# A change to a kernel

A Trainium2 kernel in raw Bass. Each change is traced through the code before it is run; then its result is given, and at the end why.

## The inputs

From the reference program:

~~~python
kernel_name = 'mk_flamingo_gated_d2_seqx_r4_f0cb65'
~~~

The reference program's inputs, by name, type and shape:

~~~text
x: float32 [16, 100, 256]
ctx_1024: float32 [16, 361, 256]
mask_Bx1xSxS2_bk1: bool [16, 1, 100, 361]
g_xattn: float32 [2]
g_ffn: float32 [2]
L0_xattn_Wq: float32 [256, 256]
L0_xattn_bq: float32 [256]
L0_xattn_Wk: float32 [256, 256]
L0_xattn_bk: float32 [256]
L0_xattn_Wv: float32 [256, 256]
L0_xattn_bv: float32 [256]
L0_xattn_Wo: float32 [256, 256]
L0_xattn_bo: float32 [256]
L0_ffn_W_gate_router: float32 [256, 8]
L0_ffn_expert_bias: float32 [8]
L0_ffn_Wg: float32 [8, 256, 192]
L0_ffn_Wu: float32 [8, 256, 192]
L0_ffn_Wd: float32 [8, 192, 256]
L0_ffn_Wg_s: float32 [256, 192]
L0_ffn_Wu_s: float32 [256, 192]
L0_ffn_Wd_s: float32 [192, 256]
L1_xattn_W_q: float32 [256, 256]
L1_xattn_W_k: float32 [256, 256]
L1_xattn_W_v: float32 [256, 256]
L1_xattn_W_o: float32 [256, 256]
L1_xattn_b_o: float32 [256]
L1_ffn_gate_W: float32 [8, 256]
L1_ffn_gate_b: float32 [8]
L1_ffn_wi_W: float32 [1024, 256]
L1_ffn_wi_b: float32 [1024]
L1_ffn_wo_W: float32 [256, 1024]
L1_ffn_wo_b: float32 [256]
L1_ffn_lora_A: float32 [8, 4, 256]
L1_ffn_lora_B: float32 [8, 1024, 4]
~~~

## The kernel

This version passes the check below. Parts that the changes do not touch are left out, as marked.

~~~python
import concourse.bass as bass
from concourse import mybir
from contextlib import ExitStack
F32 = mybir.dt.float32
F32R = mybir.dt.float32r
BF16 = mybir.dt.bfloat16
U8 = mybir.dt.uint8
U32 = mybir.dt.uint32
ALU = mybir.AluOpType
ACT = mybir.ActivationFunctionType
AX = mybir.AxisListType
B, S, S2, D, H = 16, 100, 361, 256, 16
HD = D // H
P = 128
KT = D // P
HH = H // KT
GB = 4
NG = B // GB
GT = GB * S
NKT = -(-S2 // P)
KROWS = [min(P, S2 - t * P) for t in range(NKT)]
# ... lines 22 to 30 stand in the diff
E1, R1, F1 = 8, 4, 1024
NFT1 = F1 // P
EPS = 1e-5
ROUTE_EPS = 1e-20
MASKED = -1e15
SCALE = float(HD) ** -0.5
KPART = [0, 1, 2, 0, 1, 0]
QPART = [0, 0, 0, 1, 1, 2]
NST = len(KPART)
KRUNS = [(0, 3), (3, 2), (5, 1)]
SROWS = NST * HD
MROWS = 2
KSROWS = SROWS + MROWS
def build(nc, io, out):
    ctx = ExitStack()
    with ctx:
        def sb(name, shape, dt=F32):
            return ctx.enter_context(nc.sbuf_tensor(name, shape, dt))
        def sem(name):
            return ctx.enter_context(nc.semaphore(name))
        def dram(name, shape, dt):
            return nc.dram_tensor(name, shape, dt, kind="Internal").ap()
        ps = ctx.enter_context(nc.psum_tensor("ps", [P, 8, 512], F32))
        x_sb = sb("x_sb", [S, B, D])
        ident = sb("ident", [P, P])
        iota8 = sb("iota8", [S, E])
        w_attn = [{n: sb(f"w{n}{l}", [P, KT, D]) for n in "qkvo"} for l in range(2)]
        bq4 = [sb(f"bq4_{l}", [P, KT]) for l in range(2)]
# ... lines 59 to 62 left out
        stat = sb("stat", [S, B, 6])
        mean_var = sb("mean_var", [S, B, 2])
        var_eps = sb("var_eps", [S, B])
        rstd = sb("rstd", [S, B])
        neg_half = sb("neg_half", [S, B])
        xn = sb("xn", [S, GB, D])
        xT = sb("xT", [P, KT, B * S])
        scr_q = dram("scr_q", [NST, KT, P, B * S], BF16)
        scr_k = dram("scr_k", [2, NST, KT, P, S2], BF16)
        scr_ones = dram("scr_ones", [MROWS, H * S2 + NKT * P - S2], BF16)
        scr_pad = dram("scr_pad", [SROWS, NKT * P - S2], BF16)
# ... lines 74 to 78 left out
        s_x = [sem(f"x_loaded{g}") for g in range(NG)]
        s_wa = [{n: sem(f"attn{l}_w{n}") for n in "kqvo"} for l in range(2)]
        s_wq = [sem(f"wq_scaled{l}") for l in range(2)]
# ... lines 82 to 89 stand in the diff
              "mhi", "msplit", "mT", "mp", "sT", "exp", "pv", "o_copied", "oT", "rec", "on", "onv", "onT", "onT_copied", "wo",
              "addb", "x")
        sa = [{n: sem(f"a{l}_{n}") for n in AN if l == 0 or n not in ("bias", "biasT", "onv")} for l in range(2)]
# ... lines 93 to 96 left out
        s0 = {n: sem(f"f0_{n}") for n in ("lgT", "lg_copied", "lg", "sc", "rt", "wT", "wT_copied", "w_stored", "w_bc",
                                          "g", "u", "silu", "gu", "h", "y", "y_copied", "yT", "x",
                                          "whi", "wlo", "xh", "xl", "hi", "lo")}
        s1 = {n: sem(f"f1_{n}") for n in ("lgT", "lg_copied", "lg", "rt", "rT", "rT_copied", "h_ready", "h", "y",
                                          "y_copied", "yT", "x", "whi", "wlo", "xh", "xl", "hi", "lo", "rTl")}
        s_ones = sem("ones_kept")
        s_rows = sem("stack_rows_restored")
        s_vones = sem("value_ones_restored")
        s_out = sem("out_stored")
        GA = E1 * R1 + E1
        T = {}
        def overlay(place, *groups):
            base, end = nc.sbuf_base, nc.sbuf_base
            for group in groups:
                with ExitStack() as scope:
                    for name, shape, dt in group:
                        T[name] = scope.enter_context(nc.sbuf_tensor(name, shape, dt))
# ... lines 114 to 145 left out
        kp, kr, lgT, yT, prob, wbc, xh, xl = (T[n] for n in ("kp", "kr", "lgT", "yT", "prob", "wbc", "xh", "xl"))
        qr, qp, gu, hh, hlo, hhi, KS, QS, masku, maskTu, biasq, biasT = (
# ... lines 148 to 151 left out
        Wg, Wu, Wd, Wgh, Wuh, Wdh, Wgl, Wul, Wdl = (T[f"W{n}{part}"] for part in ("", "h", "l") for n in "gud")
# ... lines 153 to 162 left out
        Wr = asb("Wr", [P, KT, E])
# ... lines 164 to 175 left out
        WgA = asb("WgA", [P, KT, GA])
# ... lines 177 to 187 left out
            return sum(1 + (t * P // F != (t * P + P - 1) // F) for t in range(i - 1))
# ... lines 189 to 195 stand in the diff
        block = ctx.enter_context(nc.Block())
        @block.sync
        def _(sp):
# ... lines 199 to 204 left out
            def mask_load(n, p, fresh):
                if not fresh:
                    sp.wait_ge(sa[0]["biasT"], START + n - 1)
                    sp.sem_inc(s_held, 1)
                sp.dma_start(masku[p][:, :], io["mask"][n]).then_inc(s_mask[p], 16)
# ... lines 210 to 221 stand in the diff
                a, d = sa[l], sd
                if half == 0:
                    sp.wait_ge(d["kst"][p], 16 * len(KRUNS) * (idx + 1))
# ... lines 225 to 231 left out
            def q_load(l, n, p, half):
                hs = slice(half * HH, (half + 1) * HH)
                sp.dma_start(QS[p][0:SROWS, hs, :],
                             scr_q[:, :, :, bass.ds(n * S, S)].rearrange("j k (d h) n -> (j k d) h n", h=H)[:, hs]).then_inc(sd["kload"][half][p], 16)
# ... lines 236 to 244 stand in the diff
                for g in range(NG):
                    sp.dma_start(x_sb[:, g * GB:(g + 1) * GB, :],
                                 io["x"][g * GB:(g + 1) * GB].rearrange("b s d -> s b d")).then_inc(s_x[g], 16)
            def small_vectors():
# ... lines 249 to 252 left out
                sp.dma_start(gates[:, 2:4], io["g_ffn"].partition_broadcast(P)).then_inc(s_const, 16)
                sp.dma_start(iota8[:, :], io["iota8"].partition_broadcast(S)).then_inc(s_const, 16)
                sp.dma_start(ebias[:, :], io["L0_ffn_expert_bias"].partition_broadcast(S)).then_inc(s_const, 16)
# ... lines 256 to 262 stand in the diff
                        sp.dma_start(w[:, k, F:FTOT].rearrange("p (e f) -> p e f", e=E),
                                     io[ro][:, k * P:(k + 1) * P].rearrange("e p f -> p e f")).then_inc(s_wf[0], 16)
# ... lines 265 to 283 left out
            def attn(l):
# ... lines 285 to 290 left out
                if l == 0:
                    for n in range(2):
                        mask_load(n, n, True)
# ... lines 294 to 301 stand in the diff
                    for p in range(2):
                        sp.dma_start(KS[p][SROWS:KSROWS, :], scr_ones).then_inc(s_rows, 16)
                        sp.dma_start(KS[p][0:SROWS, H * S2:], scr_pad).then_inc(s_rows, 16)
# ... lines 305 to 312 stand in the diff
                    q_load(l, 0, 0, half)
                q_store(l, 1)
# ... lines 315 to 346 left out
        def _(pool):
            nc.gpsimd.memset(neg_half[:, :], -0.5).then_inc(s_setup, 1)
# ... lines 349 to 361 stand in the diff
                pool.sem_inc(s_held, 1)
# ... lines 363 to 372 left out
            def k3(l, n):
                a = sa[l]
                pool.wait_ge(a["k2"], START + n + 1)
                nc.gpsimd.tensor_tensor(kp[:, 2, :, :], kr[:, :, :], kp[:, 1, :, :], ALU.subtract).then_inc(a["k3"], 1)
            def attn(l):
                def split_q(g):
                    u = g % 2
                    q = sq[u]
                    pool.wait_ge(q["q2"], START + l * JQ + g // 2 + 1)
                    nc.gpsimd.tensor_tensor(qp[u][:, 2, :, :], qr[u][:, :, :], qp[u][:, 1, :, :], ALU.subtract).then_inc(q["q3"], 1)
                if l == 0:
# ... lines 384 to 398 stand in the diff
                    bias(0, 0, 0, True)
# ... lines 400 to 406 left out
                with pool.Fori(0, B // 2 - 1) as i:
                    for u in range(2):
                        n = 2 * i + u + 2
                        k3(l, n)
# ... lines 411 to 420 stand in the diff
                    pool.wait_ge(s0["y"], START + NFT0 * g + i - 1)
# ... lines 422 to 427 left out
                    else:
                        half = F * (e + 1) - (i - 2) * P
                        nc.gpsimd.tensor_tensor(hh[i % 2][0:half, :], gu[i % 2][0:half, :], wbc[0:half, e, :],
                                                ALU.mult).then_inc(s0["h"], 1)
# ... lines 432 to 440 stand in the diff
            act.dma_start(w0[0][:, :, :], io["L0_xattn_Wk"].rearrange("(k p) n -> p k n", p=P)).then_inc(s_wa[0]["k"], 16)
            act.dma_start(bk[0][:, :], io["L0_xattn_bk"]).then_inc(s_bias, 16)
            act.dma_start(bq4[0][:, :], io["L0_xattn_bq"]).then_inc(s_bias, 16)
            act.dma_start(ident[:, :], io["ident"]).then_inc(s_ident, 16)
            act.dma_start(w0[1][:, :, :], io["L0_xattn_Wq"].rearrange("(k p) n -> p k n", p=P)).then_inc(s_wa[0]["q"], 16)
            act.dma_start(w0[2][:, :, :], io["L0_xattn_Wv"].rearrange("(k p) n -> p k n", p=P)).then_inc(s_wa[0]["v"], 16)
# ... lines 447 to 465 stand in the diff
                act.wait_ge(q["stored"], START + 16 * NST * (l * JQ + j))
# ... lines 467 to 470 left out
            def q_second(l, g):
                u, j = g % 2, g // 2
# ... lines 473 to 482 stand in the diff
                    act.wait_ge(d["kst"][stored[0]], 16 * len(KRUNS) * stored[1])
# ... lines 484 to 489 left out
            def v_copy(l, n, p, part):
                a = sa[l]
                act.wait_ge(a["v_ready"], START + 2 * n + part + 1)
                if part == 0:
                    nc.scalar.activation(V1[p][:, 0:2, :, 0:HD],
                                         ps[:, 4, :].rearrange("p (t h e) -> p t h e", t=2, h=H), ACT.Copy).then_inc(a["v_copied"], 1)
                else:
                    nc.scalar.activation(V1[p][0:KROWS[2], 2, :, 0:HD],
                                         ps[0:KROWS[2], 5, 0:D].rearrange("p (h e) -> p h e", h=H), ACT.Copy).then_inc(a["v_copied"], 1)
# ... lines 499 to 523 left out
            def step(l, b, u, i, has_o, has_k, has_2, has_b):
# ... lines 525 to 530 left out
                exps(l, b, 1, range(NKT))
# ... lines 532 to 538 stand in the diff
                if has_k:
# ... lines 540 to 543 left out
            def attn(l):
                if l == 1:
# ... lines 546 to 565 stand in the diff
                    act.wait_ge(s_const, NCONST)
# ... lines 567 to 576 left out
                with act.Fori(1, B // 2 - 2) as i:
                    for u in range(2):
# ... lines 579 to 585 stand in the diff
                act.wait_ge(s[ups], START + count * g)
# ... lines 587 to 601 stand in the diff
                rows = tile_rows0(i)
                act.wait_ge(s0["y"], START + NFT0 * g + max(i - 1, 0))
# ... lines 604 to 608 left out
            def group0(g, first, last):
                for i in range(NFT0):
                    rows = tile_rows0(i)
                    act.wait_ge(s0["g"], START + NFT0 * g + i + 1)
                    act.wait_ge(s0["gu"], START + NFT0 * g + max(i - 1, 0))
# ... lines 614 to 619 stand in the diff
                                             ACT.Copy).then_inc(s0["wT_copied"], 1)
                hidden_high(NFT0 - 1, g)
                if not last:
                    tokens_high(s0, g + 1, "u", NFT0)
                act.wait_ge(s0["y"], START + NFT0 * (g + 1))
                nc.scalar.activation(yT[:, :, :], ps[:, 4:4 + KT, 0:GT], ACT.Copy).then_inc(s0["y_copied"], 1)
# ... lines 626 to 631 stand in the diff
            act.dma_start(BT[:, :], io["loraBT"]).then_inc(s_wf[1], 16)
            attn(1)
            act.wait_ge(sa[1]["x"], START + B)
# ... lines 635 to 644 stand in the diff
            def group1(g, last):
                for i in range(NFT1):
# ... lines 647 to 657 left out
            with act.Fori(0, NG - 1) as g:
                group1(g, False)
# ... lines 660 to 666 stand in the diff
            def stats(p, b, done, count):
                dve.wait_ge(done, START + count)
                dve.sem_inc(s_held, 1)
                nc.vector.bn_stats(stat[:, b, :], x_sb[:, b, :]).then_inc(sn["stat"], 1)
            def stats_end(p, b0, b1):
# ... lines 672 to 686 stand in the diff
                dve.wait_ge(q["q3"], START + l * JQ + j)
                for m in range(KT):
                    dve.wait_ge(q["q1"], START + KT * (l * JQ + j) + m + 1)
                    nc.vector.scalar_tensor_tensor(qr[u][:, m, :], ps[:, QBANK[g] + m, 0:GT], bq4[l][:, m:m + 1], qp[u][:, 0, m, :],
                                                   ALU.add, ALU.subtract).then_inc(q["rest1"], 1)
# ... lines 692 to 741 left out
            def k_rest(l, n, m):
                a = sa[l]
                if m == 0:
                    dve.wait_ge(a["k3"], START + n)
                dve.wait_ge(a["k1"], START + KT * n + m + 1)
                nc.vector.scalar_tensor_tensor(kr[:, m, :], ps[:, 4 + m, 0:S2], bk[l][:, m:m + 1], kp[:, 0, m, :],
                                               ALU.add, ALU.subtract).then_inc(a["k_rest1"], 1)
            def maxima(l, n, p, h0, h1, banks):
                a = sa[l]
                if h0 == 0:
                    if l == 0:
                        dve.wait_ge(a["bias"], START + n + 1)
                        dve.sem_inc(s_held, 1)
                    dve.wait_ge(a["mT"], START + n)
                    dve.sem_inc(s_held, 1)
                for h in range(h0, h1):
                    if l == 0:
                        dve.wait_ge(a["s_ready"], START + H * n + h + 1)
                        dve.sem_inc(s_held, 1)
                        nc.vector.tensor_tensor_reduce(ps[0:S, banks[h % len(banks)], 0:S2], ps[0:S, banks[h % len(banks)], 0:S2], biasq[p][:, :], 1.0,
                                                       -3.0e38, ALU.add, ALU.max, mx[:, h:h + 1]).then_inc(a["max"], 1)
                    else:
                        dve.wait_ge(a["s_ready"], START + H * n + h + 1)
                        nc.vector.reduce_max(mx[:, h:h + 1], ps[0:S, banks[h % len(banks)], 0:S2], axis=AX.X).then_inc(a["max"], 1)
# ... lines 766 to 797 left out
            def step(l, b, u, i, has_o, has_k, has_2, has_b):
# ... lines 799 to 813 left out
# ... lines 814 to 831 stand in the diff
# ... lines 832 to 834 left out
                with dve.Fori(1, B // 2 - 2) as i:
# ... lines 836 to 853 stand in the diff
# ... lines 854 to 858 left out
            def hidden_low(s, i, count, rows):
                dve.wait_ge(s["hi"], START + count + i + 1)
                nc.vector.tensor_tensor(hlo[i % 2][0:rows, :], hh[i % 2][0:rows, :], hhi[i % 2][0:rows, :].bitcast(F32),
# ... lines 862 to 868 stand in the diff
# ... lines 869 to 885 left out
            def group0(g, last):
                for i in range(NFT0):
                    rows = tile_rows0(i)
                    dve.wait_ge(s0["silu"], START + NFT0 * g + i + 1)
                    dve.wait_ge(s0["u"], START + NFT0 * g + i + 1)
                    if i < 2:
                        dve.wait_ge(s0["y"], START + NFT0 * g)
                        dst = hh[i % 2]
                    else:
                        dve.wait_ge(s0["h"], START + scaled(NFT0 - 1) * g + scaled(max(i - 2, 1)))
                        dst = gu[i % 2]
                    nc.vector.tensor_tensor(dst[0:rows, :], ps[0:rows, 2 + i % 2, 0:GT], sg[i % 2][0:rows, :],
# ... lines 898 to 903 stand in the diff
                residual(s0, 0, g)
            with dve.Fori(0, NG - 1) as g:
                group0(g, False)
            stats_end(Q1, 0, B - GB)
            group0(NG - 1, True)
            stats_end(Q1, B - GB, B)
# ... lines 910 to 916 stand in the diff
# ... lines 917 to 929 left out
            group1(NG - 1, True)
# ... lines 931 to 964 stand in the diff
# ... lines 965 to 975 left out
            def project_v(l, n, p, t, k, last_k):
                a = sa[l]
                if t != 1 and k == 0:
                    pe.wait_ge(a["k_rest1"], START + KT * last_k + t // 2 + 1)
                dst = ps[0:KROWS[t], 4 + t // 2, (t % 2) * D:(t % 2 + 1) * D]
                x = mm(dst, cT[p][:, k, t * P:t * P + KROWS[t]], w_attn[l]["v"][:, k, :],
                       start=k == 0, stop=k == KT - 1)
                if t > 0 and k == KT - 1:
                    x.then_inc(a["v_ready"], 1)
# ... lines 985 to 1041 left out
            def step(l, b, u, i, has_o, has_k, has_2, has_b):
# ... lines 1043 to 1064 left out
                weigh(l, b, u, 0)
# ... lines 1066 to 1071 stand in the diff
                        if has_b:
                            project_v(l, b + 1, 1 - u, t, k, b + 2 if has_2 else B - 1)
                        if k == t % 2:
                            next_score(9 + t)
                next_score(12)
# ... lines 1077 to 1087 stand in the diff
                weigh(l, b, u, 3)
                if has_k:
                    project_k(l, b + 3, 1 - u, i + 1 + u, 1)
            def attn(l):
# ... lines 1092 to 1131 stand in the diff
                step(l, 0, 0, l * IB, False, True, True, True)
# ... lines 1133 to 1137 left out
                    step(l, b, b % 2, b // 2 + l * IB, True, b + 3 < B, b + 2 < B, b + 1 < B)
# ... lines 1139 to 1144 stand in the diff
                for t in range(GB):
                    for k in range(KT):
                        x = nc.tensor.transpose(ps[0:S, 6 + t // 2, (t % 2) * D + k * P:(t % 2) * D + (k + 1) * P],
                                                yT[:, k, t * S:(t + 1) * S], ident[:, :])
# ... lines 1149 to 1161 stand in the diff
            x.then_inc(s0["lg"], 1)
# ... lines 1163 to 1186 left out
            def down0(i, g):
# ... lines 1188 to 1191 left out
                for m in range(KT):
                    cols = slice(m * P, (m + 1) * P)
# ... lines 1194 to 1202 stand in the diff
                    if i > 1:
# ... lines 1204 to 1219 stand in the diff
                if b % HH == HH - 1:
# ... lines 1221 to 1271 left out
def kernel(**inputs):
# ... lines 1273 to 1298 left out
    arrays, io = {}, {}
# ... lines 1300 to 1302 left out
        io[n] = nc.dram_tensor(f"in_{n}", v.shape, mybir.dt.from_np(v.dtype), kind="ExternalInput").ap()
# ... lines 1304 to 1307 left out
~~~

## The check

Each version is built for the chip and then run in the instruction-level simulator with its race detector on. The run must end, and the outputs must be finite and agree with the reference within bounds. A version can fail by a data race, a semaphore race, a deadlock, NaN or inf, wrong values, a read of memory that it has not written, or a refusal by the build. The simulator fills memory that was never written with NaN and refuses most reads of bytes that still belong to an earlier tile.

## Change 1, to the kernel above

~~~diff
--- before.py
+++ after.py
@@ -22,9 +22,8 @@
 HQ = 4
 NHG = H // HQ
 SBANKS = (2, 3)
-SBANKS0 = (2, 3, 6, 7)
-QBANK = (0, 2, 0, 0)
-Q3_AT = (5, 10)
+SBANKS0 = (2, 3, 0, 1)
+QBANK = (0, 2, 0, 6)
 E, F = 8, 192
 FTOT = F + E * F
 NFT0 = -(-F // P) + E * F // P
@@ -82,8 +81,12 @@
         s_wf = [sem(f"ffn_weights{l}") for l in range(2)]
         s_setup = sem("setup_vec")
         s_gates = sem("gates_ready")
+        s_wr = sem("router_loaded")
         Q0, F0, Q1, F1N = range(4)
-        sn = {n: sem(f"norm_{n}") for n in ("stat", "mv", "veps", "rstd", "xn", "xnT", "xT0", "xT1")}
+        NBANKS = ((6, 2), (2,), (6,), (2,))
+        GE = NG - 1
+        NORM_AT = (4, 7, 10)
+        sn = {n: sem(f"norm_{n}") for n in ("stat", "mv", "veps", "rstd", "xn", "xnT", "xT")}
         sq = [{n: sem(f"q_{n}{u}") for n in ("ready", "q1", "rest1", "q2", "q3", "stored")} for u in range(2)]
         JQ = NG // 2
         AN = ("k_ready", "k1", "k_rest1", "k2", "k3", "v_ready", "v_copied", "bias", "biasT", "s_ready", "max",
@@ -189,7 +192,7 @@
         def tile_col0(i):
             return i * P if i < 2 else F + (i - 2) * P
         NCONST = 16 * 9
-        NSETUP = 8
+        NSETUP = 7
         s_held = sem("held_waits")
         START = 1
         COUNTED = [v for d in (sn, *sq, sa[0], s0, sa[1], s1) for v in d.values()]
@@ -210,12 +213,17 @@
                 sp.dma_start(maskTu[p][:, :, :], io["maskT"][n]).then_inc(s_mask[p], 16)
             def k_store(l, n, p, idx):
                 a, d = sa[l], sd
-                sp.wait_ge(a["k3"], START + n + 1)
                 if idx > 0 if isinstance(idx, int) else True:
                     for half in range(2):
                         sp.wait_ge(d["kload"][half][p], 32 * idx)
-                sp.sem_inc(s_held, 1)
-                for j, parts in KRUNS:
+                for j, parts in reversed(KRUNS):
+                    if parts == 1:
+                        sp.wait_ge(a["k1"], START + KT * (n + 1))
+                    elif parts == 2:
+                        sp.wait_ge(a["k2"], START + n + 1)
+                    else:
+                        sp.wait_ge(a["k3"], START + n + 1)
+                    sp.sem_inc(s_held, 1)
                     sp.dma_start(scr_k[p, j:j + parts].rearrange("j k p n -> p (j k) n"),
                                  kp[:, 0:parts, :, :].rearrange("p j k n -> p (j k) n")).then_inc(d["kst"][p], 16)
             def k_load(l, n, p, idx, half, fresh):
@@ -236,9 +244,13 @@
             def q_store(l, g):
                 u = g % 2
                 q = sq[u]
-                sp.wait_ge(q["q3"], START + l * JQ + g // 2 + 1)
-                sp.sem_inc(s_held, 1)
                 for r in range(NST):
+                    if QPART[r] == 0:
+                        sp.wait_ge(q["q1"], START + KT * (l * JQ + g // 2 + 1))
+                    elif QPART[r] == 1:
+                        sp.wait_ge(q["q2"], START + l * JQ + g // 2 + 1)
+                    else:
+                        sp.wait_ge(q["q3"], START + l * JQ + g // 2 + 1)
                     sp.dma_start(scr_q[r, :, :, g * GT:(g + 1) * GT].rearrange("k p n -> p k n"),
                                  qp[u][:, QPART[r], :, :]).then_inc(q["stored"], 16)
             def x_load():
@@ -256,7 +268,7 @@
                 sp.dma_start(gb_b[:, :], io["L1_ffn_gate_b"].partition_broadcast(S)).then_inc(s_const, 16)
                 sp.dma_start(wob[:, :], io["L1_ffn_wo_b"]).then_inc(s_const, 16)
             def later_weights():
-                sp.dma_start(Wr[:, :, :], io["L0_ffn_W_gate_router"].rearrange("(k p) e -> p k e", p=P)).then_inc(s_wf[0], 16)
+                sp.dma_start(Wr[:, :, :], io["L0_ffn_W_gate_router"].rearrange("(k p) e -> p k e", p=P)).then_inc(s_wr, 16)
                 for w, sh, ro in ((Wg, "L0_ffn_Wg_s", "L0_ffn_Wg"), (Wu, "L0_ffn_Wu_s", "L0_ffn_Wu")):
                     sp.dma_start(w[:, :, 0:F], io[sh].rearrange("(k p) f -> p k f", p=P)).then_inc(s_wf[0], 16)
                     for k in range(KT):
@@ -294,8 +306,10 @@
                     small_vectors()
                     sp.wait_ge(s_started, 1)
                     sp.wait_ge(s_setup, NSETUP)
-                    sp.dma_start(scr_ones, KS[0][SROWS:KSROWS, :]).then_inc(s_ones, 16)
-                    sp.dma_start(scr_pad, KS[0][0:SROWS, H * S2:]).then_inc(s_ones, 16)
+                    sp.dma_start(KS[0][SROWS:KSROWS, :], KS[1][SROWS:KSROWS, :]).then_inc(s_rows, 16)
+                    sp.dma_start(KS[0][0:SROWS, H * S2:], KS[1][0:SROWS, H * S2:]).then_inc(s_rows, 16)
+                    sp.dma_start(scr_ones, KS[1][SROWS:KSROWS, :]).then_inc(s_ones, 16)
+                    sp.dma_start(scr_pad, KS[1][0:SROWS, H * S2:]).then_inc(s_ones, 16)
                 if l == 1:
                     sp.wait_ge(s0["y"], START + NFT0 * NG)
                     sp.wait_ge(s_ones, 32)
@@ -305,8 +319,8 @@
                 k_store(l, 0, 0, l * IB)
                 for half in range(2):
                     k_load(l, 0, 0, l * IB, half, True)
+                q_store(l, 0)
                 ctx_load(l, 2, 0, False)
-                q_store(l, 0)
                 k_store(l, 1, 1, l * IB)
                 sp.wait_ge(sq[0]["stored"], START + 16 * NST * (l * JQ + 1))
                 for half in range(2):
@@ -349,13 +363,12 @@
             for c in COUNTED:
                 pool.sem_inc(c, START)
             pool.sem_inc(s_started, 1)
-            def norm(p):
-                pool.wait_ge(sn["mv"], START + B * (p + 1))
-                nc.gpsimd.tensor_scalar(var_eps[:, :], mean_var[:, :, 1], EPS, None, ALU.add).then_inc(sn["veps"], 1)
-                pool.wait_ge(sn["veps"], START + p + 1)
-                for g in range(NG):
-                    t = slice(g * GB, (g + 1) * GB)
-                    nc.gpsimd.tensor_tensor(rstd[:, t], var_eps[:, t], neg_half[:, t], ALU.pow).then_inc(sn["rstd"], 1)
+            def norm(p, g):
+                t = slice(g * GB, (g + 1) * GB)
+                pool.wait_ge(sn["mv"], START + B * p + GB * (g + 1))
+                nc.gpsimd.tensor_scalar(var_eps[:, t], mean_var[:, t, 1], EPS, None, ALU.add).then_inc(sn["veps"], 1)
+                pool.wait_ge(sn["veps"], START + NG * p + g + 1)
+                nc.gpsimd.tensor_tensor(rstd[:, t], var_eps[:, t], neg_half[:, t], ALU.pow).then_inc(sn["rstd"], 1)
             def bias(n, p, idx, fresh):
                 a, d = sa[0], sd
                 pool.wait_ge(s_mask[p], 32 * (idx + 1))
@@ -384,15 +397,17 @@
                     nc.gpsimd.memset(KS[1][:, :], 1.0).then_inc(s_setup, 1)
                     for p in range(2):
                         nc.gpsimd.memset(V1[p][:, :, :, :], 1.0).then_inc(s_setup, 1)
-                    norm(Q0)
+                    for g in range(NG):
+                        norm(Q0, g)
                     k3(l, 0)
+                    split_q(0)
                 else:
                     pool.wait_ge(s0["y"], START + NFT0 * NG)
                     for p in range(2):
                         nc.gpsimd.memset(V1[p][:, :, :, HD:HD + 1], 1.0).then_inc(s_vones, 1)
-                    norm(Q1)
                     k3(l, 0)
-                split_q(0)
+                    split_q(0)
+                    norm(Q1, GE)
                 k3(l, 1)
                 split_q(1)
                 if l == 0:
@@ -411,10 +426,12 @@
                         if l == 0:
                             bias(n, u, i + 1, False)
                             biasT_(n, u, False)
+                for g in range(GE):
+                    norm(2 * l + 1, g)
             attn(0)
             pool.wait_ge(sa[0]["x"], START + B)
-            norm(F0)
-            with pool.Fori(0, NG) as g:
+            norm(F0, GE)
+            def scale_hidden(g):
                 pool.wait_ge(s0["w_bc"], START + 16 * (g + 1))
                 for i in range(2, NFT0):
                     pool.wait_ge(s0["gu"], START + NFT0 * g + i + 1)
@@ -432,9 +449,14 @@
                         pool.wait_ge(s0["h"], START + own + 1)
                         nc.gpsimd.tensor_tensor(hh[i % 2][half:P, :], gu[i % 2][half:P, :], wbc[half:P, e + 1, :],
                                                 ALU.mult).then_inc(s0["h"], 1)
+            with pool.Fori(0, NG - 1) as g:
+                scale_hidden(g)
+            for g in range(GE):
+                norm(Q1, g)
+            scale_hidden(NG - 1)
             attn(1)
             pool.wait_ge(sa[1]["x"], START + B)
-            norm(F1N)
+            norm(F1N, GE)
         @block.scalar
         def _(act):
             w0 = [w_attn[0][n] for n in "kqvo"]
@@ -447,19 +469,14 @@
             act.dma_start(w0[3][:, :, :], io["L0_xattn_Wo"].rearrange("(k p) n -> p k n", p=P)).then_inc(s_wa[0]["o"], 16)
             act.wait_ge(s_started, 1)
             act.wait_ge(s_bias, 32)
-            def norm(p):
-                with act.Fori(0, NG // 2) as j:
-                    for u in range(2):
-                        g = 2 * j + u
-                        act.wait_ge(sn["xnT"], START + GB + B * p + GB * (g + 1))
-                        nc.scalar.activation(xT[:, :, bass.ds(g * GT, GT)], ps[:, 2 * u:2 * u + KT, 0:GT],
-                                             ACT.Copy).then_inc(sn[f"xT{u}"], 1)
+            nc.scalar.activation(bq4[0][:, :], bq4[0][:, :], ACT.Copy, scale=SCALE).then_inc(s_wq[0], 1)
+            def norm(p, g):
+                act.wait_ge(sn["xnT"], START + GB + B * p + GB * (g + 1))
+                bank = NBANKS[p][g % len(NBANKS[p])]
+                nc.scalar.activation(xT[:, :, g * GT:(g + 1) * GT], ps[:, bank:bank + KT, 0:GT], ACT.Copy).then_inc(sn["xT"], 1)
             def scale_q(l):
                 act.wait_ge(s_wa[l]["q"], 16)
                 nc.scalar.activation(w_attn[l]["q"][:, :, :], w_attn[l]["q"][:, :, :], ACT.Copy, scale=SCALE).then_inc(s_wq[l], 1)
-                if l == 0:
-                    nc.scalar.activation(bq4[0][:, :], bq4[0][:, :], ACT.Copy, scale=SCALE).then_inc(s_wq[l], 1)
-                    act.wait_ge(s_wq[l], 2)
             def q_first(l, g):
                 u, j = g % 2, g // 2
                 q = sq[u]
@@ -473,10 +490,9 @@
                 q = sq[u]
                 act.wait_ge(q["rest1"], START + KT * (l * JQ + j + 1))
                 nc.scalar.activation(qp[u][:, 1, :, :], qr[u][:, :, :], ACT.Copy).then_inc(q["q2"], 1)
-            def copy_logits(s, n):
-                for g in range(NG):
-                    act.wait_ge(s["lgT"], START + g + 1)
-                    nc.scalar.activation(lgT[0:n, g * GT:(g + 1) * GT], ps[0:n, 4 + g, 0:GT], ACT.Copy).then_inc(s["lg_copied"], 1)
+            def copy_logits(s, n, g):
+                act.wait_ge(s["lgT"], START + g + 1)
+                nc.scalar.activation(lgT[0:n, g * GT:(g + 1) * GT], ps[0:n, 4 + g % 2, 0:GT], ACT.Copy).then_inc(s["lg_copied"], 1)
             def k_first(l, n, m, stored):
                 a, d = sa[l], sd
                 if m == 0 and stored is not None:
@@ -532,7 +548,11 @@
                 if has_b:
                     for part in range(2):
                         v_copy(l, b + 1, 1 - u, part)
+                else:
+                    norm(2 * l + 1, 0)
                 exps(l, b, 2, range(NKT))
+                if not has_b:
+                    norm(2 * l + 1, 1)
                 exps(l, b, 3, range(NKT))
                 if has_b:
                     max_load(l, b + 1, 1 - u, (u, i + 1))
@@ -546,20 +566,30 @@
                     act.wait_ge(s0["w_stored"], START + 16)
                 for m in range(KT):
                     k_first(l, 0, m, (1, IB) if l else None)
-                scale_q(l)
+                if l == 0:
+                    scale_q(l)
                 k_second(l, 0)
                 if l == 0:
                     act.wait_ge(s_setup, NSETUP)
-                for part in range(2):
-                    v_copy(l, 0, 0, part)
-                norm(2 * l)
+                    for part in range(2):
+                        v_copy(l, 0, 0, part)
+                    norm(Q0, 0)
+                    norm(Q0, 1)
                 q_first(l, 0)
                 q_second(l, 0)
+                if l == 0:
+                    norm(Q0, 2)
+                    norm(Q0, 3)
+                else:
+                    for part in range(2):
+                        v_copy(l, 0, 0, part)
                 for m in range(KT):
                     k_first(l, 1, m, (0, l * IB + 1))
                 k_second(l, 1)
                 q_first(l, 1)
                 q_second(l, 1)
+                if l == 1:
+                    norm(Q1, GE)
                 if l == 0:
                     act.wait_ge(s_ident, 16)
                     nc.scalar.activation(ident_bf[:, :], ident[:, :], ACT.Copy).then_inc(s_gates, 1)
@@ -579,7 +609,12 @@
                         step(l, 2 * i + u, u, i + l * IB, True, True, True, True)
                 for b in range(B - 4, B):
                     step(l, b, b % 2, b // 2 + l * IB, True, b + 3 < B, b + 2 < B, b + 1 < B)
+                s, n = ((s0, E), (s1, GA))[l]
+                norm(2 * l + 1, 2)
+                for g in range(2):
+                    copy_logits(s, n, g)
                 copy_on(l, B - 1)
+                copy_logits(s, n, 2)
             def high(s, dst, src):
                 nc.scalar.activation(dst, src, ACT.Copy).then_inc(s["whi"], 1)
             def tokens_high(s, g, ups, count):
@@ -587,15 +622,16 @@
                 nc.scalar.activation(xh[:, :, :], xT[:, :, bass.ds(g * GT, GT)], ACT.Copy).then_inc(s["xh"], 1)
             attn(0)
             act.wait_ge(sa[0]["x"], START + B)
-            act.wait_ge(s_wf[0], 16 * 10)
+            act.wait_ge(s_wf[0], 16 * 9)
             for w, wh in ((Wg, Wgh), (Wu, Wuh)):
                 for k in range(KT):
                     high(s0, wh[:, k, :], w[:, k, :])
+                if w is Wg:
+                    norm(F0, GE)
+                    copy_logits(s0, E, GE)
+            tokens_high(s0, 0, "u", NFT0)
             for rows, t in ((P, slice(0, 1)), (F - P, slice(1, 2)), (P, slice(2, NFT0))):
                 high(s0, Wdh[0:rows, t, :], Wd[0:rows, t, :])
-            norm(F0)
-            copy_logits(s0, E)
-            tokens_high(s0, 0, "u", NFT0)
             act.wait_ge(s0["lg"], START + 1)
             nc.scalar.activation(sc[:, :, :], ps[0:S, 6, 0:B * E], ACT.Sigmoid).then_inc(s0["sc"], 1)
             def hidden_high(i, g):
@@ -614,6 +650,8 @@
                     nc.scalar.activation(sg[i % 2][0:rows, :], ps[0:rows, i % 2, 0:GT], ACT.Silu).then_inc(s0["silu"], 1)
                     if i > 0:
                         hidden_high(i - 1, g)
+                    if last and i - 1 in NORM_AT:
+                        norm(Q1, NORM_AT.index(i - 1))
                     if i == 1 and first:
                         act.wait_ge(s0["wT"], START + 1)
                         nc.scalar.activation(wT.rearrange("e (g n) -> e g n", g=NG), ps[0:E, 4:4 + NG, 0:GT],
@@ -626,6 +664,7 @@
             group0(0, True, False)
             with act.Fori(1, NG - 1) as g:
                 group0(g, False, False)
+            scale_q(1)
             group0(NG - 1, False, True)
             act.dma_start(wiT[:, :, :], io["wiT"].rearrange("(k p) n -> p k n", p=P)).then_inc(s_wf[1], 16)
             act.dma_start(woT[:, :, :], io["woT"].rearrange("(t p) n -> p t n", p=P)).then_inc(s_wf[1], 16)
@@ -635,10 +674,10 @@
             act.wait_ge(s_wf[1], 16 * 6)
             high(s1, wih[:, :, :], wiT[:, :, :])
             high(s1, BTh[:, :], BT[:, :])
+            norm(F1N, GE)
+            copy_logits(s1, GA, GE)
+            tokens_high(s1, 0, "h_ready", NFT1)
             high(s1, woh[:, :, :], woT[:, :, :])
-            norm(F1N)
-            copy_logits(s1, GA)
-            tokens_high(s1, 0, "h_ready", NFT1)
             act.wait_ge(s1["rT"], START + 1)
             nc.scalar.activation(rTh[:, :].rearrange("e (g n) -> e g n", g=NG), ps[0:E1 * R1, 4:4 + NG, 0:GT],
                                  ACT.Copy).then_inc(s1["rT_copied"], 1)
@@ -660,7 +699,6 @@
             group1(NG - 1, True)
         @block.vector
         def _(dve):
-            nc.vector.memset(KS[0][:, :], 1.0).then_inc(s_setup, 1)
             nc.vector.memset(bq4[1][:, :], 0.0).then_inc(s_setup, 1)
             nc.vector.memset(bk[1][:, :], 0.0).then_inc(s_setup, 1)
             nc.vector.memset(ps[:, 6, :], 0.0).then_inc(s_setup, 1)
@@ -672,15 +710,15 @@
                 dve.wait_ge(sn["stat"], START + B * p + b1)
                 for b in range(b0, b1):
                     nc.vector.bn_aggr(mean_var[:, b, :], stat[:, b, :]).then_inc(sn["mv"], 1)
-            def norm(p):
-                with dve.Fori(0, NG) as g:
-                    dve.wait_ge(sn["rstd"], START + NG * p + g + 1)
-                    dve.sem_inc(s_held, 1)
-                    for t in range(GB):
-                        b = g * GB + t
-                        dve.wait_ge(sn["xnT"], START + B * p + b + 1)
-                        nc.vector.tensor_scalar(xn[:, t, :], x_sb[:, b, :], mean_var[:, bass.ds(b, 1), 0], rstd[:, bass.ds(b, 1)],
-                                                ALU.subtract, ALU.mult).then_inc(sn["xn"], 1)
+            def norm(p, g):
+                dve.wait_ge(sn["rstd"], START + NG * p + g + 1)
+                if p > 0:
+                    dve.wait_ge((sa[0], s0, sa[1])[p - 1]["x"], START + GB * (g + 1))
+                for t in range(GB):
+                    b = g * GB + t
+                    dve.wait_ge(sn["xnT"], START + B * p + b + 1)
+                    nc.vector.tensor_scalar(xn[:, t, :], x_sb[:, b, :], mean_var[:, b, 0:1], rstd[:, b:b + 1],
+                                            ALU.subtract, ALU.mult).then_inc(sn["xn"], 1)
             def q_rest(l, g):
                 u, j = g % 2, g // 2
                 q = sq[u]
@@ -814,18 +852,31 @@
                 if has_k:
                     k_rest(l, b + 3, 0)
             def attn(l):
-                for m in range(KT):
-                    k_rest(l, 0, m)
-                norm(2 * l)
-                q_rest(l, 0)
+                if l == 0:
+                    stats_x(0)
+                    stats_x(1)
+                    norm(Q0, 0)
+                    stats_x(2)
+                    for m in range(KT):
+                        k_rest(l, 0, m)
+                    norm(Q0, 1)
+                    stats_x(3)
+                    norm(Q0, 2)
+                    q_rest(l, 0)
+                    norm(Q0, 3)
+                else:
+                    for m in range(KT):
+                        k_rest(l, 0, m)
+                    q_rest(l, 0)
+                    norm(Q1, GE)
                 for m in range(KT):
                     k_rest(l, 1, m)
                 q_rest(l, 1)
                 k_rest(l, 2, 0)
                 q_rest(l, 2)
-                maxima(l, 0, 0, 0, Q3_AT[1] + 3, SBANKS0)
+                maxima(l, 0, 0, 0, H // 2, SBANKS0)
                 q_rest(l, 3)
-                maxima(l, 0, 0, Q3_AT[1] + 3, H, SBANKS0)
+                maxima(l, 0, 0, H // 2, H, SBANKS0)
                 split_max(l, 0)
                 if l == 0:
                     dve.wait_ge(s_const, NCONST)
@@ -836,18 +887,24 @@
                     for u in range(2):
                         step(l, 2 * i + u, u, i + l * IB, True, True, True, True)
                 for b in range(B - 4, B):
+                    if b == B - 1:
+                        norm(2 * l + 1, 0)
                     step(l, b, b % 2, b // 2 + l * IB, True, b + 3 < B, b + 2 < B, b + 1 < B)
-                stats_end(2 * l + 1, 0, B - 1)
+                    if b == B - 3:
+                        stats_end(2 * l + 1, 0, GE * GB)
+                norm(2 * l + 1, 1)
+                norm(2 * l + 1, 2)
+                stats_end(2 * l + 1, GE * GB, B - 1)
                 divide(l, B - 1)
                 add_bias(l, B - 1)
                 add_attention(l, B - 1)
                 stats_end(2 * l + 1, B - 1, B)
+            def stats_x(g):
+                dve.wait_ge(s_x[g], 16)
+                for b in range(g * GB, (g + 1) * GB):
+                    nc.vector.bn_stats(stat[:, b, :], x_sb[:, b, :]).then_inc(sn["stat"], 1)
+                stats_end(Q0, g * GB, (g + 1) * GB)
             dve.wait_ge(s_started, 1)
-            for g in range(NG):
-                dve.wait_ge(s_x[g], 16)
-                for t in range(GB):
-                    x = nc.vector.bn_stats(stat[:, g * GB + t, :], x_sb[:, g * GB + t, :]).then_inc(sn["stat"], 1)
-            stats_end(Q0, 0, B)
             def low(s, whole, dst, src, hi):
                 dve.wait_ge(s["whi"], START + whole)
                 nc.vector.tensor_tensor(dst, src, hi.bitcast(F32), ALU.subtract).then_inc(s["wlo"], 1)
@@ -862,7 +919,7 @@
                                         ALU.subtract).then_inc(s["lo"], 1)
             attn(0)
             dve.wait_ge(sa[0]["x"], START + B)
-            norm(F0)
+            norm(F0, GE)
             n = 0
             for w, wh, wl in ((Wg, Wgh, Wgl), (Wu, Wuh, Wul)):
                 for k in range(KT):
@@ -898,6 +955,8 @@
                                             ALU.mult).then_inc(s0["gu"], 1)
                     if i > 0:
                         hidden_low(s0, i - 1, NFT0 * g, tile_rows0(i - 1))
+                    if last and i + 1 in NORM_AT:
+                        norm(Q1, NORM_AT.index(i + 1))
                 hidden_low(s0, NFT0 - 1, NFT0 * g, P)
                 if not last:
                     tokens_low(s0, g + 1)
@@ -910,7 +969,7 @@
             dve.wait_ge(s0["x"], START + B)
             attn(1)
             dve.wait_ge(sa[1]["x"], START + B)
-            norm(F1N)
+            norm(F1N, GE)
             low(s1, 1, wil[:, :, :], wiT[:, :, :], wih[:, :, :])
             low(s1, 2, BTl[:, :], BT[:, :], BTh[:, :])
             tokens_low(s1, 0)
@@ -931,34 +990,40 @@
         @block.tensor
         def _(pe):
             mm = nc.tensor.matmul
-            def norm(p):
-                if p == Q0:
-                    pe.sem_inc(sn["xnT"], GB)
-                with pe.Fori(0, NG // 2) as j:
-                    for u in range(2):
-                        g = 2 * j + u
-                        pe.wait_ge(sn[f"xT{u}"], START + JQ * p + j)
-                        for t in range(GB):
-                            pe.wait_ge(sn["xn"], START + B * p + GB * g + t + 1)
-                            for k in range(KT):
-                                x = nc.tensor.transpose(ps[:, 2 * u + k, t * S:(t + 1) * S], xn[:, t, k * P:(k + 1) * P], ident[0:S, 0:S])
-                            x.then_inc(sn["xnT"], 1)
-            def normed(p):
-                for u in range(2):
-                    pe.wait_ge(sn[f"xT{u}"], START + JQ * (p + 1))
+            def norm(p, g):
+                banks = NBANKS[p]
+                if g >= len(banks):
+                    pe.wait_ge(sn["xT"], START + NG * p + g + 1 - len(banks))
+                for t in range(GB):
+                    pe.wait_ge(sn["xn"], START + B * p + GB * g + t + 1)
+                    for k in range(KT):
+                        x = nc.tensor.transpose(ps[:, banks[g % len(banks)] + k, t * S:(t + 1) * S],
+                                                xn[:, t, k * P:(k + 1) * P], ident[0:S, 0:S])
+                    x.then_inc(sn["xnT"], 1)
             def project_q(l, g, m):
                 q = sq[g % 2]
-                if g >= 2:
-                    pe.wait_ge(sq[0]["rest1"], START + KT * (l * JQ + g - 1))
+                if m == 0:
+                    pe.wait_ge(sn["xT"], START + NG * 2 * l + (NG if l == 0 and g == 1 else g + 1))
+                    if g == 2:
+                        pe.wait_ge(sq[0]["rest1"], START + KT * (l * JQ + 1))
                 for k in range(KT):
                     x = mm(ps[:, QBANK[g] + m, 0:GT], w_attn[l]["q"][:, k, m * P:(m + 1) * P],
                            xT[:, k, g * GT:(g + 1) * GT], start=k == 0, stop=k == KT - 1)
                 x.then_inc(q["ready"], 1)
-            def logits(s, w, n):
-                for g in range(NG):
-                    for k in range(KT):
-                        x = mm(ps[0:n, 4 + g, 0:GT], w[:, k, :], xT[:, k, g * GT:(g + 1) * GT], start=k == 0, stop=k == KT - 1)
-                    x.then_inc(s["lgT"], 1)
+            def logits(l, g):
+                s, w, n = ((s0, Wr, E), (s1, WgA, GA))[l]
+                if g == 0 and l == 0:
+                    pe.wait_ge(s_wr, 16)
+                elif g == 0:
+                    pe.wait_ge(s_wf[1], 16 * 6)
+                pe.wait_ge(sn["xT"], START + NG * (2 * l + 1) + g + 1)
+                if g >= 2:
+                    pe.wait_ge(s["lg_copied"], START + g - 1)
+                else:
+                    pe.wait_ge(sa[l]["v_copied"], START + 2 * B)
+                for k in range(KT):
+                    x = mm(ps[0:n, 4 + g % 2, 0:GT], w[:, k, :], xT[:, k, g * GT:(g + 1) * GT], start=k == 0, stop=k == KT - 1)
+                x.then_inc(s["lgT"], 1)
             def project_k(l, n, p, idx, m):
                 a, d = sa[l], sd
                 if m == 0:
@@ -1066,6 +1131,8 @@
                 next_score(7)
                 if has_o:
                     project_o(l, b - 1)
+                if not has_b:
+                    norm(2 * l + 1, 0)
                 next_score(8)
                 for t in range(NKT):
                     for k in range(KT):
@@ -1077,11 +1144,17 @@
                 for t in range(NKT):
                     score_T(l, b, u, 2, t)
                     next_score(13 + t)
+                if not has_b:
+                    norm(2 * l + 1, 1)
+                    logits(l, 0)
                 weigh(l, b, u, 1)
                 for t in range(NKT):
                     score_T(l, b, u, 3, t)
                     if t == 1 and has_b:
                         turn_max(l, b + 1, b)
+                if not has_b:
+                    norm(2 * l + 1, 2)
+                    logits(l, 1)
                 if has_k:
                     project_k(l, b + 3, 1 - u, i + 1 + u, 0)
                 weigh(l, b, u, 2)
@@ -1092,40 +1165,49 @@
                 pe.wait_ge(s_wa[l]["k"], 16)
                 for m in range(KT):
                     project_k(l, 0, 0, l * IB, m)
-                pe.wait_ge(s_wa[l]["v"], 16)
-                for t in range(NKT):
-                    for k in range(KT):
-                        project_v(l, 0, 0, t, k, 0)
-                norm(2 * l)
-                pe.wait_ge(s_wq[l], 1)
-                normed(2 * l)
-                for m in range(KT):
-                    project_q(l, 0, m)
+                def values():
+                    pe.wait_ge(s_wa[l]["v"], 16)
+                    for t in range(NKT):
+                        for k in range(KT):
+                            project_v(l, 0, 0, t, k, 0)
+                def queries(g):
+                    for m in range(KT):
+                        project_q(l, g, m)
+                if l == 0:
+                    values()
+                    pe.wait_ge(s_setup, NSETUP)
+                    norm(Q0, 0)
+                    norm(Q0, 1)
+                pe.wait_ge(s_wq[l], 2 - l)
+                queries(0)
+                if l == 0:
+                    norm(Q0, 2)
+                    norm(Q0, 3)
+                else:
+                    values()
                 for m in range(KT):
                     project_k(l, 1, 1, l * IB, m)
-                for m in range(KT):
-                    project_q(l, 1, m)
+                queries(1)
+                if l == 1:
+                    norm(Q1, GE)
                 for m in range(KT):
                     project_k(l, 2, 0, 1 + l * IB, m)
-                for m in range(KT):
-                    project_q(l, 2, m)
+                queries(2)
+                queries(3)
                 pe.wait_ge(s_wa[l]["o"], 16)
                 pe.wait_ge(sq[1]["rest1"], START + KT * (l * JQ + 1))
-                if l == 0:
-                    pe.wait_ge(s_setup, NSETUP)
                 pe.sem_inc(sa[l]["exp"], 2)
                 pe.sem_inc(sa[l]["pv"], NHG)
                 for half in range(2):
                     pe.wait_ge(sd["kload"][half][0], 32 * (l * IB + 1))
                 for h in range(H):
+                    if h == 2:
+                        pe.wait_ge(sq[0]["rest1"], START + KT * JQ * (l + 1))
                     score(l, 0, 0, h, SBANKS0)
-                    if h in Q3_AT:
-                        project_q(l, 3, Q3_AT.index(h))
+                pe.wait_ge(sq[1]["rest1"], START + KT * JQ * (l + 1))
                 turn_max(l, 0, None)
-                for u in range(2):
-                    pe.wait_ge(sq[u]["rest1"], START + KT * JQ * (l + 1))
+                pe.wait_ge(s_rows, 32 if l == 0 else 32 + 64)
                 if l == 1:
-                    pe.wait_ge(s_rows, 64)
                     pe.wait_ge(s_vones, 2)
                 if l == 0:
                     pe.wait_ge(s_gates, 1)
@@ -1139,6 +1221,7 @@
                 turn_o(l, B - 1, B - 1)
                 turn_on(l, B - 1)
                 project_o(l, B - 1)
+                logits(l, 2)
             def turn_y(s, g, copies):
                 pe.wait_ge(s["y_copied"], START + copies * (g + 1))
                 pe.wait_ge(s["x"], START + GB * g)
@@ -1149,13 +1232,13 @@
                     if t % 2:
                         x.then_inc(s["yT"], 1)
             pe.wait_ge(s_started, 1)
+            pe.sem_inc(sn["xnT"], GB)
             pe.wait_ge(s_ident, 16)
             attn(0)
             pe.wait_ge(sa[0]["x"], START + B)
-            pe.wait_ge(s_wf[0], 16 * 10)
-            norm(F0)
-            normed(F0)
-            logits(s0, Wr, E)
+            pe.wait_ge(s_wf[0], 16 * 9)
+            norm(F0, GE)
+            logits(0, GE)
             pe.wait_ge(s0["lg_copied"], START + NG)
             for b in range(B):
                 x = nc.tensor.transpose(ps[0:S, 6, b * E:(b + 1) * E], lgT[0:E, b * S:(b + 1) * S], ident[0:E, 0:E])
@@ -1194,9 +1277,13 @@
                     x = split_mm(ps[:, 4 + m, 0:GT], (Wdh[0:rows, i, cols], Wdl[0:rows, i, cols]),
                                  (hhi[i % 2][0:rows, :], hlo[i % 2][0:rows, :]), i == 0, i == NFT0 - 1)
                 x.then_inc(s0["y"], 1)
-            def group0(g, first):
+            def group0(g, first, last):
                 for i in range(NFT0):
                     up0(i, g)
+                    if last and i in NORM_AT:
+                        if i == NORM_AT[0]:
+                            pe.wait_ge(s0["x"], START + GB * (NG - 1))
+                        norm(Q1, NORM_AT.index(i))
                     if first and i == 1:
                         spread_weights()
                         pe.wait_ge(s0["wlo"], START + 7)
@@ -1204,16 +1291,18 @@
                         down0(i - 2, g)
                 down0(NFT0 - 2, g)
                 down0(NFT0 - 1, g)
+                if last:
+                    pe.wait_ge(sn["xT"], START + NG * Q1 + GE)
                 turn_y(s0, g, 1)
             pe.wait_ge(s0["wlo"], START + 4)
-            group0(0, True)
-            with pe.Fori(1, NG) as g:
-                group0(g, False)
+            group0(0, True, False)
+            with pe.Fori(1, NG - 1) as g:
+                group0(g, False, False)
+            group0(NG - 1, False, True)
             attn(1)
             pe.wait_ge(sa[1]["x"], START + B)
-            norm(F1N)
-            normed(F1N)
-            logits(s1, WgA, GA)
+            norm(F1N, GE)
+            logits(1, GE)
             pe.wait_ge(s1["lg_copied"], START + NG)
             for b in range(B):
                 x = nc.tensor.transpose(ps[0:S, 6 + b // HH, (b % HH) * GA:(b % HH + 1) * GA], lgT[:, b * S:(b + 1) * S], ident[0:GA, 0:GA])
~~~

### Trace

1. Hunks in order.
- Constants: SBANKS0 becomes (2,3,0,1), QBANK (0,2,0,6), and Q3_AT goes.
- New names: s_wr, NBANKS, GE=3, NORM_AT, and one sn["xT"] for two. NSETUP goes from 8 to 7.
- SP: k_store and q_store wait per part, Wr signals s_wr, KS[0]'s constant rows and pad are copied from KS[1], and q_store(0) moves up.
- Pool: norm per group, with norms inside attn and the FFN.
- ACT: per-group norm and copy_logits, bias scaling moved up, scale_q(1) moved up, and splits reordered.
- DVE: KS[0] memset gone, stats interleaved, norms spread.
- PE: the same spreading, new waits, logits in banks 4 and 5.

2. Setup count. Pool: neg_half, KS[1], two V1 = 4. DVE: bq4[1], bk[1], bank 6 = 3. The sum is 7 and NSETUP is 7.

3. Who writes KS[0] rows 96:98 and the pad? SP waits `s_setup, NSETUP`, so KS[1] is set, then two DMAs give s_rows 32. k_load fills only rows 0:96 of the head columns, which is disjoint. PE waits s_rows only after the first score loop. Does score read those rows? In layer 1 the old code restored the same bytes and waited at that same late place, so the score loop does not depend on them. Layer 1 waits 32+64=96, the full sum, so no partial DMA completion can satisfy it. Closed.

4. k_store in reverse: part 0 waits k1 at START+2(n+1), two parts wait k2, three parts wait k3. kst still gains 48 per store and k_first waits for full multiples. q_store similarly maps QPART 0/1/2 to q1/q2/q3, and stored still gains 16*NST.

5. bq4[0]: `act.wait_ge(s_wq[l], 2)` is removed. Can q_first read an unfinished bias? PE waits s_wq[0]>=2 before queries(0), and q_first waits for q["ready"] from PE, so the scale's completion is ordered through PE. s_wq[1] gets one increment and PE waits 2-1=1.

6. Opening of layer 0, for a deadlock. DVE: stats_x(0), stats_x(1), norm 0. Batches 0..3 need xnT START+1..4, supplied by PE's sem_inc of 4. Pool needs mv 4 and then 8, both available. DVE stats_x(2), k_rest, norm 1 then needs xnT START+5..8, from PE norm 0, which sits after values(), which needs k_rest1: already issued. Pool's norm 3 needs mv 16 from stats_x(3), after norm 1. DVE norm 2 needs transposes 5..8, PE norm 1. q_rest(0) needs ACT q_first(0), after ACT norms 0 and 1. DVE norm 3 needs PE norm 2, after queries(0), which needs only xT START+1. No cycle.

7. Banks there. Norm uses 6,2,6,2 (each with its neighbour). PE norm 2 waits xT START+1, norm 3 START+2. Query 1 goes to bank 2 after xT START+4; query 2 to bank 0 after rest1 of query 0; query 3 to bank 6 after xT START+4. Head 0 score enters bank 2 after query 1's rest1; head 2 enters bank 0 after query 2's rest1 (START+KT*2). DVE does eight maxima, q_rest(3), then the rest; query 3 was already issued. turn_max waits for query 3's rest1. Closed.

8. Bank 6's zeros are now overwritten on all 128 partitions, columns 0:400. Could zero partitions be needed? The overwritten values are finite; the lines of weigh and turn_o are left out, so nothing printed shows a reader that needs zeros.

9. Last attention step, b=15. DVE norm(2l+1,0) precedes step 15; stats_end(0..12) follows step 13. The old code found 15 stats after step 15, one per step, so 12 are in by step 13. Batch 0 needs xnT START+17 at p=1, with 16 transposes plus 4 given. PE writes bank 2 after xn, which DVE issues after the maxima of batch 15. PE norm 1 waits xT START+5: ACT norm 0 precedes exps 2. ACT norm 1 precedes exps 3; PE norm 2 waits xT START+6. DVE norm 1 follows step 15, whose output work concerns batch 14, since divide(B-1) is outside; PE has issued project_o(14) before norm 0. No circular wait appears.

10. Logits: g=0,1 go to banks 4,5 after v_copied START+32; g=2 waits lg_copied START+1, g=3 START+2. ACT copies 0 and 1, then copy_on, then 2, matching PE's project_o then logits(2). lgT may overlay kp/kr, but their last uses lead into KS[15]'s loads and scores, already complete.

11. Wr and s_wr: the issue point of later_weights is left out, and so are three of the six s_wf[1] loads and the layer-1 Wq load that scale_q(1) awaits earlier. The printed lines show separate allocations for w_attn and `asb` for Wr and WgA. s_wf[0] falls from 10 to 9 in both printed waits, matching the moved DMA.

12. Final FFN group: NFT0=14. DVE norms follow tiles 3,6,9; PE's follow up0(4),(7),(10); ACT's are in trips 5,8,11. Pool norms Q1 0..2 have mv from `stats_end(Q1, 0, B - GB)`. At trip 4 PE waits s0 x START+12, so banks 6 and 7 are free of the earlier turn_y. At trip 7 it waits xT START+9, from ACT trip 5, needing up0(5): issued. Trip 10 waits 10, from ACT trip 8. Before turn_y it waits 11. xT columns 0:1200 are overwritten, while group 3 uses the last 400 through xh/xl. Closed.

13. Layer 1 opening: PE queries(0), values, project_k(1), queries(1), norm 3. ACT has the matching order. DVE norm 3 needs xnT up to START+48, i.e. 44 transposes, which Q1 groups 0..2 supply. mean_var and rstd reuse is ordered, since DVE's aggregation waits for statistics issued after its own norm, which waited rstd.

14. Moving tokens_high ahead of the Wd and woh splits keeps the whi order, so low() counts hold.

15. Forecast: no fault is found. The riskiest new access is the norm transpose into banks 6 and 7 in the last FFN group, closed by the s0["x"] wait and the xT START+11 wait before turn_y. The remaining risk is the left-out weight load positions, a hang if late.

Verdict before the run: it passes the check (chance of passing: 77 in 100).

### Result

The version passed the check.

## Why change 1 passed

A near version deadlocked:

~~~text
DeadlockException: Deadlock detected!
simulate(): machine quiescent with 40 timeline(s) still parked — deadlock:
  core 0 I-1188: parked on SemWait { wait: SyncWait { sync_type: semaphore, id: 144, ant_name: Some("a0_k_rest1"), wait_mode: sem_ge_imm, wait_value: Some(3), wait_reg: None }, receive_overhead_ns: 8 }
  core 0 I-2867: parked on SemWait { wait: SyncWait { sync_type: semaphore, id: 128, ant_name: Some("norm_xnT"), wait_mode: sem_ge_imm, wait_value: Some(6), wait_reg: None }, receive_overhead_ns: 7 }
[cut]
~~~

From that version to this one:

~~~diff
--- before.py
+++ after.py
@@ -858,7 +858,7 @@
                     norm(Q0, 0)
                     stats_x(2)
-                    norm(Q0, 1)
                     for m in range(KT):
                         k_rest(l, 0, m)
+                    norm(Q0, 1)
                     stats_x(3)
                     norm(Q0, 2)
~~~

The tightest place is the opening of layer 0 on the Vector queue. `norm(Q0, 1)` begins with batch 4, which waits for `sn["xnT"]` at START+5 = 6. START plus `pe.sem_inc(sn["xnT"], GB)` gives only 5, so the sixth count must come from a transpose in the Tensor engine's `norm(Q0, 0)`. That call stands after `values()`, and `project_v` there waits for `a["k_rest1"]` at 2 and then 3. Only `k_rest(l, 0, m)` on the Vector engine raises that semaphore to 2 and then 3.

In this version both `k_rest` calls stand before `norm(Q0, 1)`, so `values()` can finish and `norm(Q0, 0)` can run. The near version put `norm(Q0, 1)` first, which closes the cycle. Its message fits: I-2867, parked on `norm_xnT` at 6, is the Vector wait of batch 4. I-1188 waits for `a0_k_rest1` at 3. The Tensor engine would stop earlier, at 2, so this is likely the Scalar engine's `k_second`, whose wait is left out. Either way the missing increments stand behind the parked Vector wait.

The rule comes from the code and is confirmed by the message; the Trainium skill's page "DVE: scalar operands, raw-bit mode, write accounting and state across instructions" says that the Vector engine's queue is one in-order queue.

On a chip. No chip run of this version is shown, and a pass in the simulator leaves that open.

The trace in hindsight. The forecast was right. Step 6 decided it: it names "stats_x(2), k_rest, norm 1" and finds `k_rest1` "already issued" before the wait for the transposes. Step 6 has one false clause: "queries(0), which needs only xT START+1". `pe.wait_ge(s_wq[l], 2 - l)` also makes it wait for 2; both increments come from the Scalar engine before its norms, so no cycle follows. Steps 8, 9, 10 and 11 lean on left-out lines: readers of bank 6, the inside of `step`, the overlay, and the later weight loads. For the simulator, the pass settles the doubts about bank 6 and about loads issued too late.

To carry over. When a change interleaves normalisation with other work on in-order engine queues, take each wait beyond the initial credit and check that every increment its producer needs from the waiting engine stands earlier than the wait on that engine's own queue.
